# A change to a kernel

A Trainium2 kernel in raw Bass. Each change is traced through the code before it is run; then its result is given, and at the end why.

## The inputs

From the reference program:

~~~python
kernel_name = 'mk_prb_d2_jaxref_r8_1ea637'
~~~

The reference program's inputs, by name, type and shape:

~~~text
L0_attn_input_tensor: float32 [8, 512, 128]
L0_attn_in_proj_w: float32 [512, 128]
L0_attn_conv_w: float32 [256, 4]
L0_attn_conv_b: float32 [256]
L0_attn_x_proj_w: float32 [40, 256]
L0_attn_dt_proj_w: float32 [256, 8]
L0_attn_dt_proj_b: float32 [256]
L0_attn_A_log: float32 [256, 16]
L0_attn_D_skip: float32 [256]
L0_attn_out_proj_w: float32 [128, 256]
L0_attn_ln0_g: float32 [128]
L0_attn_ln0_b: float32 [128]
L0_attn_q_w: float32 [128, 128]
L0_attn_q_b: float32 [128]
L0_attn_k_w: float32 [128, 128]
L0_attn_k_b: float32 [128]
L0_attn_w_g: float32 [128, 1]
L0_attn_proj_w: float32 [128, 128]
L0_attn_proj_b: float32 [128]
L0_attn_fl_w: float32 [128, 128]
L0_attn_fl_b: float32 [128]
L0_attn_lni_g: float32 [128]
L0_attn_lni_b: float32 [128]
L0_attn_ln1_g: float32 [128]
L0_attn_ln1_b: float32 [128]
L0_attn_d1_w: float32 [512, 128]
L0_attn_d1_b: float32 [512]
L0_attn_d2_w: float32 [128, 512]
L0_attn_d2_b: float32 [128]
L0_attn_ln2_g: float32 [128]
L0_attn_ln2_b: float32 [128]
L0_ffn_W1: float32 [8, 128, 512]
L0_ffn_b1: float32 [8, 512]
L0_ffn_W2: float32 [8, 512, 128]
L0_ffn_b2: float32 [8, 128]
L0_ffn_Wr: float32 [128, 8]
L0_ffn_br: float32 [8]
L0_ffn_gamma: float32 [128]
L0_ffn_beta: float32 [128]
L1_attn_wq: float32 [1024, 128]
L1_attn_bq: float32 [1024]
L1_attn_wk: float32 [1024, 128]
L1_attn_bk: float32 [1024]
L1_attn_wv: float32 [1024, 128]
L1_attn_bv: float32 [1024]
L1_attn_wo: float32 [128, 1024]
L1_attn_bo: float32 [128]
L1_ffn_Wg: float32 [128, 8]
L1_ffn_bg: float32 [8]
L1_ffn_W1: float32 [8, 128, 512]
L1_ffn_W2: float32 [8, 512, 128]
L1_ffn_W3: float32 [8, 128, 512]
~~~

## The kernel

This version passes the check below. Parts that the changes do not touch are left out, as marked.

~~~python
from contextlib import ExitStack
import numpy as np
import concourse.bass as bass
from concourse import mybir
ALU = mybir.AluOpType
ACT = mybir.ActivationFunctionType
AX = mybir.AxisListType
F32 = mybir.dt.float32
BF16 = mybir.dt.bfloat16
U32 = mybir.dt.uint32
I32 = mybir.dt.int32
B, S, D = 8, 512, 128
P = 128
TILES = S // P
INNER = 2 * D
HALVES = INNER // P
STATES = 16
RANK = D // 16
TAPS = 4
PAD = TAPS - 1
HEADS, DK = 16, 64
PAIRS = HEADS // 2
EXPERTS = 8
HID = 4 * D
CHUNKS = HID // P
PICKS = 2
MOE_ROWS = P
MOE_TILES = (S * PICKS + EXPERTS * (MOE_ROWS - 1)) // MOE_ROWS
SLOTS = 3
# ... lines 30 to 42 left out
for _name, _n in (("in_res", INNER), ("x_bc", HALVES * 96), ("x_dt", HALVES * RANK),
                  ("out_proj", HALVES * D), ("q", D), ("k", D), ("proj", D), ("fl", D), ("d1", HID),
                  ("d2", CHUNKS * D), ("router", EXPERTS), ("gate", EXPERTS),
                  ("wq", HEADS * DK), ("wk", HEADS * DK),
                  ("wv", HEADS * DK), ("wo", PAIRS * D)):
    WEIGHTS[_name] = (sum(n for _, n in WEIGHTS.values()), _n)
N_WEIGHTS = sum(n for _, n in WEIGHTS.values())
class Signal:
    def __init__(self, ctx, nc, name, per, unit=1, lead=2):
        self.sem, self.per, self.unit, self.lead = ctx.enter_context(nc.semaphore(name)), per, unit, lead
    def at(self, b, k=None):
        k = self.per if k is None else k
        return b * (self.per * self.unit) + (self.lead * self.per + k) * self.unit
    def head_start(self, engine):
        engine.sem_inc(self.sem, self.lead * self.per * self.unit)
class Part:
    def __init__(self, signal, base, per):
        self.whole, self.sem, self.base, self.per = signal, signal.sem, base, per
    def at(self, b, k=None):
        return self.whole.at(b, self.base + (self.per if k is None else k))
# ... lines 63 to 68 stand in the diff
        self.centred, self.square, self.stats = centred, square, stats
        self.by_pe = Signal(ctx, nc, f"{name}_mean_var_spread", 3 if stats is not None else 1)
        self.s_mean, self.s_var, self.s_spread = (Part(self.by_pe, k, 1) for k in range(3))
        self.by_dve = Signal(ctx, nc, f"{name}_centred_root", 2 + ROOT_OPS if stats is not None else 1)
        self.s_centred, self.s_root = Part(self.by_dve, 0, 1), Part(self.by_dve, 1, 1 + ROOT_OPS)
        self.s_square = Signal(ctx, nc, f"{name}_square", 1)
def build(nc, xT, weights, vecs, conv_rows, dt_w, a_log, moe, experts,
          row_biases, cos, sin, identity, causal, row_of, in_u_w, outT):
    ctx = ExitStack()
    with ctx:
        def sb(name, shape, dt=F32):
            return ctx.enter_context(nc.sbuf_tensor(name, shape, dt))
        def signal(name, per=1, unit=1):
            return Signal(ctx, nc, name, per, unit)
        W = sb("W", [P, N_WEIGHTS])
        V_ = sb("V_", [P, N_VECS])
        def w(name, lo=0, n=P):
            at = WEIGHTS[name][0] + lo
            return W[:, at:at + n]
        def vec(name, k=0):
            at = VECS[name][0] + k
            return V_[:, at:at + 1]
# ... lines 91 to 93 left out
        MW = sb("MW", [P, SLOTS, MOE_COLS])
        XG = sb("XG", [P, MOE_TILES, D])
        XGT = sb("XGT", [P, MOE_TILES, MOE_ROWS])
# ... lines 97 to 115 left out
        avg = sb("avg", [P, P])
        ones = sb("ones", [P, P])
        wg_cols = sb("wg_cols", [P, P])
        X = sb("X", [P, S])
        XN = sb("XN", [P, PAD + S])
        xn = XN[:, PAD:PAD + S]
        US = sb("US", [P, HALVES, S])
        SR = sb("SR", [P, HALVES, S])
        DELTA = sb("DELTA", [P, HALVES, S])
        DU = sb("DU", [P, HALVES, S])
        DA = sb("DA", [P, 2, HALVES, S])
        D1 = sb("D1", [P, HALVES, S])
        HS = sb("HS", [P, HALVES, S])
        HC = sb("HC", [P, 2, HALVES, S])
        Y = sb("Y", [P, HALVES, S])
# ... lines 131 to 136 left out
        XNB = sb("XNB", [P, S])
        X2 = sb("X2", [P, S])
        XN2 = sb("XN2", [P, S])
        EW = sb("EW", [P, PICKS, EXPERT_COLS])
        REG = sb("REG", [P, 20, S])
        def reg(k):
            return REG[:, k, :]
        CX, CSQ, CR, H, QP, KP, Q, KN, LNI = (reg(k) for k in range(9))
# ... lines 145 to 151 stand in the diff
        PR = REG[:, 14:16, :]
        PT = REG[:, 16:18, :]
        O, OT = reg(18), reg(19)
        gate_s = sb("gate_s", [P, TILES, 64])
        YS, OUT = YG[:, 0, :, :], X3
        picked_rows = (XW, XTOK)
        HH = HC[:, :, :, :].rearrange("p a h s -> p (a h) s")
        ROT3 = sb("ROT3", [P, S])
        small = sb("small", [P, 64])
        stats = sb("stats", [P, 8, 3, 3 * TILES])
# ... lines 162 to 165 left out
        x_rows = nc.dram_tensor("x_rows", (MOE_TILES * MOE_ROWS, D), F32).ap()
        y_rows = nc.dram_tensor("y_rows", (MOE_TILES * MOE_ROWS, D), F32).ap()
        FB, FC, FM = (ctx.enter_context(nc.psum_tensor(n, [P, S], F32)) for n in ("FB", "FC", "FM"))
        G = [ctx.enter_context(nc.psum_tensor(f"G{k}", [P, S], F32)) for k in range(5)]
        n_loads, n_late = 16 * 10, 16 * 3
# ... lines 171 to 176 stand in the diff
        x_in = signal("x_in", 1, 16)
        xb_in = signal("xb_in", 1, 16)
        ew_in = [signal(f"ew_in{k}", 1, 16) for k in range(PICKS)]
        out_st = signal("out_st", 1, 16)
# ... lines 181 to 184 left out
        r_silu = signal("r_silu", 2)
        dt_mm, bc_mm = signal("dt_mm"), signal("bc_mm")
        dt_copy = signal("dt_copy")
        bc_split = signal("bc_split", 6)
        dp_mm = signal("dp_mm", 2)
        soft = signal("soft", 4)
        relu_d = signal("relu_d", 2)
# ... lines 192 to 203 left out
        m0_d = signal("m0_d")
# ... lines 205 to 209 left out
        qk_root = signal("qk_root", 2 + ROOT_OPS)
# ... lines 211 to 214 left out
        gu_d = signal("gu_d", 2 + ROOT_OPS + 1)
        g_act = signal("g_act")
        gk_d = signal("gk_d")
        proj_mm = signal("proj_mm")
        lni_d = signal("lni_d", 2)
# ... lines 220 to 226 stand in the diff
        l0a_d = signal("l0a_d", 3)
        xm_d = signal("xm_d", 2)
        lg_mm = signal("lg_mm")
        rt_d = signal("rt_d", 10)
# ... lines 231 to 234 left out
        e1_mm, e1_gelu = signal("e1_mm", PICKS * CHUNKS), signal("e1_gelu", PICKS * CHUNKS)
# ... lines 236 to 256 left out
        wo_mm = signal("wo_mm", PAIRS)
# ... lines 258 to 261 left out
        xtok_mm, xtok_c = signal("xtok_mm"), signal("xtok_c")
        pick_d = signal("pick_d", 3)
        rank_mm = signal("rank_mm")
        place_d = signal("place_d", 12)
        xw_d = signal("xw_d", PICKS)
        sc_in = Signal(ctx, nc, "sc_in", PICKS * TILES, 16, lead=0)
# ... lines 268 to 270 left out
        TURNS = -(-MOE_TILES // TILES)
        xt_mm, xt_copy = signal("xt_mm", TURNS), signal("xt_copy", TURNS)
        ug_mm = signal("ug_mm", MOE_TILES)
# ... lines 274 to 276 left out
        dn_mm = signal("dn_mm", MOE_TILES)
        yo_copy = signal("yo_copy", MOE_TILES)
        yo_st = [signal(f"yo_st{k}", MOE_TILES // SLOTS, 16) for k in range(SLOTS)]
        yg_in = Signal(ctx, nc, "yg_in", PICKS * TILES, 16, lead=0)
        ys_d = signal("ys_d")
# ... lines 282 to 291 stand in the diff
        g_stats = stats[:, 7, :, 0:1]
# ... lines 293 to 299 stand in the diff
                  gk_d, lni_d, hsm_d, m1_d, h2_d, m2_d, l0a_d, xm_d, rt_d, wb_d, yf_d, l0f_d, x2_d, xn2_d, rot_d,
                  nm_d, rec_d, o_d, x3_d, gt_d, pick_d, place_d, sx_d, hh_d, out_d] + [n.by_dve for n in norms]
        by_pool = [du_d, skip_y, y_add, y_gate, xnb_d, rope_d, xw_d, ys_d]
        by_sp = [x_in, xb_in, *ew_in, out_st, idx_rd, swap_in, tile_rd, *mw_in, xg_in, *yo_st]
# ... lines 304 to 311 left out
            PHASE_1 += [("t", u) for u in range(t_share(p), t_share(p + 1))]
            if p in X_AFTER:
                PHASE_1.append(("x", X_AFTER[p]))
# ... lines 315 to 321 stand in the diff
                ("mean_i", "b", FM, (ni.s_centred, 1)), ("ss", "b", FM, (qk_root, 2)),
# ... lines 323 to 333 stand in the diff
                ("up3", "b", FB, (e1_gelu, 4)), ("down0", "b", FM, (yf_d, 4)), ("up4", "b", FC, (e1_gelu, 5)),
                ("up5", "b", FB, (e1_gelu, 6)), ("up6", "b", FC, (e1_gelu, 7)), ("up7", "b", FB, (e1_gelu, 8)),
                ("down1", "b", FM, (yf_d, 5)), ("mean_f", "b", FB, (nf.s_centred, 1)), ("var_f", "b", FC, (nf.s_root, 1)),
                ("spread_f", "b", FB, (l0f_d, 1)), ("mean_n", "b", FC, (nx.s_centred, 1)),
                ("var_n", "b", FB, (nx.s_root, 1)), ("spread_n", "b", FC, (xn2_d, 1))):
            F_USES[key] = (of, bank, read)
        F_BANK = {key: bank for key, (of, bank, read) in F_USES.items()}
        n1.key, n0.key, ni.key, n_1.key, n_2.key, nf.key, nx.key = "x0i12fn"
# ... lines 342 to 350 left out
        RING = [G[0], G[1], FM]
        V_BANK = [G[2], G[3], G[0], FM]
# ... lines 353 to 496 left out
            sp.wait_ge(out_st.sem, out_st.at(B - 1))
        @block.tensor
        def _(pe):
# ... lines 500 to 506 stand in the diff
                    s = b if b is not None else f - 1
                    if F_BANK[key] is FM:
                        pe.wait_ge(p_exp.sem, p_exp.at(s - 1))
                    else:
                        pe.wait_ge(hc_mul.sem, hc_mul.at(s))
                else:
                    of, (read, k) = before
                    pe.wait_ge(read.sem, read.at(b if of == "b" else f, k))
                return F_BANK[key]
            def mean(n, of, b, f):
                out = bank("mean_" + n.key, b, f)
                pe.wait_ge(n.ready.sem, n.ready.at(of))
                pe.matmul(out[:, :], avg[:, :], n.x, start=True, stop=True).then_inc(n.s_mean.sem, 1)
            def token_sums(out, col, x, weights):
                for t in range(TILES):
                    mm = pe.matmul(out[:, col + t:col + t + 1], x[:, t * P:(t + 1) * P], weights[:, 0:1], start=True, stop=True)
                return mm
            def spread(out, columns, t0=0):
                for t in range(TILES):
                    mm = pe.matmul(out[:, t * P:(t + 1) * P], columns[:, t0 + t:t0 + t + 1].to_broadcast([P, P]), ident[:, :],
                                   start=True, stop=True)
                return mm
            def var(n, of, b, f):
                out = bank("var_" + n.key, b, f)
                pe.wait_ge(n.s_square.sem, n.s_square.at(of))
                token_sums(out, 0, n.square, avg).then_inc(n.s_var.sem, 1)
            def spread_root(n, of, b, f):
                out = bank("spread_" + n.key, b, f)
                pe.wait_ge(n.s_root.sem, n.s_root.at(of))
                spread(out, n.stats[:, 1, :]).then_inc(n.s_spread.sem, 1)
            def front_start(f, p, b):
# ... lines 538 to 543 left out
                elif p in (3, 4):
# ... lines 545 to 547 left out
                    for tap in range(TAPS):
                        mm = pe.matmul(out[:, :], conv_w[:, tap, h * P:(h + 1) * P], XN[:, tap:tap + S],
                                       start=tap == 0, stop=tap == TAPS - 1)
                    mm.then_inc(u_mm.sem, 1)
# ... lines 552 to 555 left out
                elif p == 7:
                    out = bank("bc", b, f)
                    pe.wait_ge(u_silu.sem, u_silu.at(f))
                    for h in range(HALVES):
                        mm = pe.matmul(out[0:96, :], w("x_bc", h * 96, 96), US[:, h, :], start=h == 0, stop=h == 1)
                    mm.then_inc(bc_mm.sem, 1)
                elif p == 8:
                    out = bank("dt", b, f)
                    for h in range(HALVES):
                        mm = pe.matmul(out[0:RANK, :], w("x_dt", h * RANK, RANK), US[:, h, :], start=h == 0, stop=h == 1)
                    mm.then_inc(dt_mm.sem, 1)
                elif p in (9, 10):
                    out = bank(f"dp{p - 9}", b, f)
                    pe.wait_ge(dt_copy.sem, dt_copy.at(f))
                    pe.matmul(out[:, :], dt_lhs[:, (p - 9) * P:(p - 8) * P], DT, start=True, stop=True).then_inc(dp_mm.sem, 1)
            def front_b(b, n, filtered=None):
                if n:
                    pe.wait_ge(db_mul.sem, db_mul.at(b, n))
                else:
                    pe.wait_ge(bc_split.sem, bc_split.at(b))
                    if filtered is not None:
                        pe.wait_ge(nx.s_root.sem, nx.s_root.at(filtered, 1))
                pe.matmul(FB[:, :], pick[:, n, :], S3[:, :], start=True, stop=True).then_inc(b_mm.sem, 1)
            def front_c(b, n, filtered=None):
# ... lines 580 to 583 left out
                pe.matmul(FC[:, :], pick[:, STATES + n, :], S3[:, :], start=True, stop=True).then_inc(c_mm.sem, 1)
            def filter_step(b, p, f):
                if p == -1:
                    out = bank("mamba", b, f)
                    pe.wait_ge(y_gate.sem, y_gate.at(b))
# ... lines 589 to 596 stand in the diff
                    pe.matmul(out[0:1, 16:16 + EXPERTS], small[:, 0:1], w("router", 0, EXPERTS), start=True, stop=True).then_inc(lg_mm.sem, 1)
                    var(n0, b, b, f)
                elif p == 2:
                    spread_root(n0, b, b, f)
                elif p == 3:
                    q_bank, k_bank = bank("q", b, f), bank("k", b, f)
                    pe.wait_ge(h_d.sem, h_d.at(b))
                    pe.matmul(q_bank[:, :], w("q"), H, start=True, stop=True).then_inc(q_mm.sem, 1)
                    pe.matmul(k_bank[:, :], w("k"), H, start=True, stop=True).then_inc(k_mm.sem, 1)
                    mean(ni, b, b, f)
                elif p == 4:
                    out = bank("ss", b, f)
# ... lines 609 to 611 left out
                    token_sums(out, TILES, M1, ones)
                    pe.wait_ge(ni.s_square.sem, ni.s_square.at(b))
                    token_sums(out, 2 * TILES, CSQ, avg).then_inc(qk_ss_mm.sem, 1)
                elif p == 5:
                    pe.wait_ge(qk_root.sem, qk_root.at(b))
                    for k, (key, done) in enumerate((("spread_q", qs_mm), ("spread_k", ks_mm), ("spread_i", is_mm))):
                        out = bank(key, b, f)
                        spread(out, qk_stats[:, 1, :], k * TILES).then_inc(done.sem, 1)
                elif p == 6:
                    out = bank("wb", b, f)
                    pe.wait_ge(rt_d.sem, rt_d.at(b, 10))
                    pe.matmul(out[:, 0:2], ones[0:1, :], small[0:1, 40:42], start=True, stop=True).then_inc(wb_mm.sem, 1)
                    out = bank("qw", b, f)
                    pe.wait_ge(q_gelu.sem, q_gelu.at(b))
                    pe.matmul(out[:, :], wg_cols[:, :], Q, start=True, stop=True).then_inc(qw_mm.sem, 1)
                elif p == 7:
                    out = bank("proj", b, f)
                    pe.wait_ge(gk_d.sem, gk_d.at(b))
                    pe.matmul(out[:, :], w("proj"), GK, start=True, stop=True).then_inc(proj_mm.sem, 1)
                elif p == 8:
# ... lines 632 to 639 stand in the diff
                    spread_root({11: n_1, 17: n_2, 25: nf, 28: nx}[p], b, b, f)
# ... lines 641 to 648 stand in the diff
                            pe.wait_ge(d1_gelu.sem, d1_gelu.at(b, c + 1))
                            pe.matmul(out[:, :], w("d2", c * D), F1[:, c, :], start=c == 0, stop=False)
                elif p == 14:
                    for c in range(2, CHUNKS):
                        pe.wait_ge(d1_gelu.sem, d1_gelu.at(b, c + 1))
                        mm = pe.matmul(F_BANK["d2"][:, :], w("d2", c * D), F1[:, c, :], start=False, stop=c == CHUNKS - 1)
                    mm.then_inc(d2_mm.sem, 1)
# ... lines 656 to 668 left out
            def expert_up(b, k, c0, f):
                pe.wait_ge(ew_in[k].sem, ew_in[k].at(b))
                for c in (c0, c0 + 1):
                    out = bank(f"up{k * CHUNKS + c}", b, f)
                    pe.matmul(out[:, :], EW[:, k, c * P:(c + 1) * P], XNB[:, :], start=True, stop=True).then_inc(e1_mm.sem, 1)
            def expert_down(b, k, c0, f):
                out = bank(f"down{k}", b, f) if c0 == 0 else F_BANK[f"down{k}"]
                for c in (c0, c0 + 1):
                    pe.wait_ge(e1_gelu.sem, e1_gelu.at(b, k * CHUNKS + c + 1))
                    mm = pe.matmul(out[:, :], EW[:, k, HID + c * D:HID + (c + 1) * D], F1[:, c, :],
                                   start=c == 0, stop=c == CHUNKS - 1)
                mm.then_inc(e2_mm.sem, 1)
            def turn_rows(b, g, bank):
                pe.wait_ge(xg_in.sem, xg_in.at(b))
                tiles = range(g * TILES, min((g + 1) * TILES, MOE_TILES))
                for k, i in enumerate(tiles):
                    mm = pe.transpose(bank[:, k * P:(k + 1) * P], XG[:, i, :], ident[:, :])
                mm.then_inc(xt_mm.sem, 1)
# ... lines 687 to 690 left out
            def up_gate(b, i):
# ... lines 692 to 696 left out
                for half in range(2):
                    for c in range(CHUNKS):
                        at = half * HID + c * P
                        mm = pe.matmul(G[g + half][:, c * P:(c + 1) * P], MW[:, i % SLOTS, at:at + P], XGT[:, i, :], start=True, stop=True)
                mm.then_inc(ug_mm.sem, 1)
            def down(b, i):
# ... lines 703 to 707 left out
                for c in range(CHUNKS):
                    mm = pe.matmul(G[4][:, 0:D], HH[:, i % 4, c * P:(c + 1) * P], MW[:, i % SLOTS, 2 * HID + c * D:2 * HID + (c + 1) * D],
                                   start=c == 0, stop=c == CHUNKS - 1, skip_group_check=True)
                mm.then_inc(dn_mm.sem, 1)
            def give_back(b, bank):
                pe.wait_ge(ys_d.sem, ys_d.at(b))
                for t in range(TILES):
                    mm = pe.transpose(bank[:, t * P:(t + 1) * P], YS[:, t, :], ident[:, :])
                mm.then_inc(yt_mm.sem, 1)
            def rank(b):
# ... lines 718 to 725 left out
                for t in range(TILES):
                    mm = pe.matmul(G[4][:, rows_at + width:rows_at + width + EXPERTS], ones_bf[:, :], picked[:, t * EXPERTS:(t + 1) * EXPERTS],
                                   start=t == 0, stop=t == TILES - 1, skip_group_check=True)
                mm.then_inc(rank_mm.sem, 1)
            def gate(b):
                pe.wait_ge(yo_copy.sem, yo_copy.at(b - 1))
                pe.wait_ge(xn2_d.sem, xn2_d.at(b))
                for t in range(TILES):
                    mm = pe.matmul(G[4][:, t * 8:(t + 1) * 8], XN2[:, t * P:(t + 1) * P], w("gate", 0, EXPERTS), start=True, stop=True)
# ... lines 735 to 743 left out
            def rows_out(b):
                n = 2 * TILES
                pe.wait_ge(v_copy.sem, v_copy.at(b, n + 1 - len(V_BANK)))
                for t in range(TILES):
                    mm = pe.transpose(V_BANK[n % len(V_BANK)][:, t * P:(t + 1) * P], XN2[:, t * P:(t + 1) * P], ident[:, :])
# ... lines 749 to 756 left out
            def project(b, m):
                j, name = m // 2, ("wq", "wk")[m % 2]
                bank = take(b, ("proj", m))
                pe.matmul(bank[:, :], w(name, j * P), XN2[:, :], start=True, stop=True).then_inc(pj_mm.sem, 1)
            def score(b, n):
# ... lines 762 to 764 left out
                bank = take(b, ("score", n))
# ... lines 766 to 770 left out
            def turn(b, n):
# ... lines 772 to 775 left out
                for c in range(t + 1):
                    mm = pe.transpose(G[2][:, c * P:(c + 1) * P], PR[:, n % 2, c * P:(c + 1) * P], ident[:, :])
                mm.then_inc(pt_mm.sem, 1)
            def weigh_values(b, n):
# ... lines 780 to 785 left out
                for c in range(t + 1):
                    mm = pe.matmul(G[3][:, col:col + DK], PT[:, n % 2, c * P:(c + 1) * P],
                                   V[:, c, j * P + h * DK:j * P + (h + 1) * DK], start=c == 0, stop=c == t)
                mm.then_inc(pv_mm.sem, 1)
            def turn_out(b, j):
                pe.wait_ge(o_d.sem, o_d.at(b, j + 1))
                bank = take(b, ("out", j))
                for t in range(TILES):
                    mm = pe.transpose(bank[:, t * P:(t + 1) * P], O[:, t * P:(t + 1) * P], ident[:, :])
# ... lines 795 to 851 left out
            def front(b):
                for p in range(12):
                    front_start(b, p, None)
                for n in range(STATES):
                    front_b(b, n)
# ... lines 857 to 863 stand in the diff
        @block.scalar
        def _(act):
            for s in by_act:
# ... lines 867 to 873 stand in the diff
            def front_start(f, p, b):
                if p == 0:
                    act.wait_ge(dp_mm.sem, dp_mm.at(f - 1))
                    square(n1, f)
                elif p in (3, 4):
# ... lines 879 to 882 left out
                    act.activation(US[:, h, :], F_BANK[f"u{h}"][:, :], ACT.Silu, bias=vec("conv_b", h)).then_inc(u_silu.sem, 1)
                elif p in (5, 6):
                    h = p - 5
                    act.wait_ge(r_mm.sem, r_mm.at(f, h + 1))
                    act.activation(SR[:, h, :], F_BANK[f"r{h}"][:, :], ACT.Silu).then_inc(r_silu.sem, 1)
                elif p in (9, 10):
# ... lines 889 to 892 left out
                    act.activation(D1[:, h, :], F_BANK[f"dp{h}"][:, :], ACT.Abs, bias=vec("dt_b", h)).then_inc(soft.sem, 1)
                    if h == 1:
                        act.wait_ge(soft.sem, soft.at(f, 2))
                        act.activation(D1[:, :, :], D1[:, :, :], ACT.Exp, scale=-1.0).then_inc(soft.sem, 1)
# ... lines 897 to 899 left out
            def front_step(b, n, halves=(0, 1)):
# ... lines 901 to 904 left out
                for h in halves:
                    act.activation(DA[:, n % 2, h, 1:S], DELTA[:, h, 1:S], ACT.Exp,
                                   scale=a_neg[:, h, n:n + 1]).then_inc(da_exp.sem, 1)
            def filter_step(b, p, f):
                if p == 0:
                    act.wait_ge(wo_mm.sem, wo_mm.at(b - 1))
                    square(n0, b)
                elif p == 3:
                    act.wait_ge(q_mm.sem, q_mm.at(b))
                    act.activation(TMP, F_BANK["q"][:, :], ACT.Square, bias=vec("q_b")).then_inc(qsq_d.sem, 1)
                    act.wait_ge(k_mm.sem, k_mm.at(b))
                    act.activation(M1, F_BANK["k"][:, :], ACT.Square, bias=vec("k_b")).then_inc(ksq_d.sem, 1)
# ... lines 917 to 928 left out
                    act.activation(YF, F_BANK["qw"][:, :], ACT.Square, accum_out=small[:, 43:44]).then_inc(g_act.sem, 1)
# ... lines 930 to 997 left out
            def copy_out(b, j):
                act.wait_ge(ot_mm.sem, ot_mm.at(b, j + 1))
                if j:
                    act.wait_ge(wo_mm.sem, wo_mm.at(b, j))
                act.activation(OT, ring_bank[("out", j)][:, :], ACT.Identity, bias=vec("bv", j)).then_inc(ot_copy.sem, 1)
# ... lines 1003 to 1038 left out
                    front_step(b, n)
            laps(act, front, phase_1, phase_2)
        @block.vector
        def _(dve):
# ... lines 1043 to 1049 stand in the diff
            dve.tensor_copy(ident_bf[:, :], ident[:, :]).then_inc(s_made, 1)
            dve.tensor_copy(causal_bf[:, :], causal_f).then_inc(s_made, 1)
            dve.memset(ones_bf[:, :], 1.0).then_inc(s_made, 1)
            dve.tensor_scalar(lower_bf[:, :], causal_f, 0.0, None, ALU.is_lt).then_inc(s_made, 1)
            dve.memset(REG[:, 0:4, :], 0.0).then_inc(s_rows, 1)
            dve.tensor_copy(pick[:, :, :], row_of_sb[:, :].unsqueeze(2).to_broadcast([96, 2 * STATES, P])).then_inc(s_made, 1)
# ... lines 1056 to 1061 stand in the diff
                x, y, xyy = stats[:, 0, :], stats[:, 1, :], stats[:, 2, :]
                dve.wait_ge(done.sem, done.at(b, k))
                dve.tensor_scalar(y.bitcast(I32), x.bitcast(I32), -0.5, ROOT_GUESS, ALU.mult, ALU.add).then_inc(done.sem, 1)
                for step in range(ROOT_STEPS):
# ... lines 1066 to 1072 left out
            def centre(n, b):
                dve.wait_ge(n.s_mean.sem, n.s_mean.at(b))
                dve.tensor_tensor(n.centred, n.x, F_BANK["mean_" + n.key][:, :], ALU.subtract).then_inc(n.s_centred.sem, 1)
            def root(n, b):
                dve.wait_ge(n.s_var.sem, n.s_var.at(b))
                dve.tensor_scalar(n.stats[:, 0, :], F_BANK["var_" + n.key][:, 0:TILES], n.eps, None, ALU.add).then_inc(n.s_root.sem, 1)
                inverse_root(b, n.stats, n.s_root, 1)
            def affine(n, b, out, gain, bias, done):
                dve.wait_ge(n.s_spread.sem, n.s_spread.at(b))
                dve.scalar_tensor_tensor(out, n.centred, gain, F_BANK["spread_" + n.key][:, :], ALU.mult, ALU.mult).then_inc(done.sem, 1)
                dve.wait_ge(done.sem, done.at(b, 1))
                dve.tensor_scalar(out, out, bias, None, ALU.add).then_inc(done.sem, 1)
            def front_start(f, p, b):
# ... lines 1086 to 1091 left out
                elif p == 2:
                    dve.wait_ge(n1.s_spread.sem, n1.s_spread.at(f))
                    dve.tensor_tensor(xn, xn, F_BANK["spread_x"][:, :], ALU.mult).then_inc(xn_done.sem, 1)
                elif p == 7:
# ... lines 1096 to 1098 left out
                    dve.tensor_copy(S3[:, :], out[0:96, :]).then_inc(bc_split.sem, 1)
                    dve.wait_ge(bc_split.sem, bc_split.at(f, 1))
                    dve.tensor_tensor(R1, out[0:96, :], S3[:, :], ALU.subtract).then_inc(bc_split.sem, 1)
                    dve.wait_ge(bc_split.sem, bc_split.at(f, 2))
                    dve.tensor_copy(S3B[:, :], R1).then_inc(bc_split.sem, 1)
                    dve.wait_ge(bc_split.sem, bc_split.at(f, 3))
                    dve.tensor_tensor(R1[64:96, :], R1[64:96, :], S3B[64:96, :], ALU.subtract).then_inc(bc_split.sem, 1)
                    dve.tensor_copy(S3[32:64, :], S3B[32:64, :]).then_inc(bc_split.sem, 1)
                    dve.wait_ge(bc_split.sem, bc_split.at(f, 5))
                    dve.tensor_copy(S3[64:96, :], R1[64:96, :]).then_inc(bc_split.sem, 1)
                elif p == 8:
                    dve.wait_ge(bc_split.sem, bc_split.at(f))
                    dve.wait_ge(dt_mm.sem, dt_mm.at(f))
                    dve.tensor_copy(DT, F_BANK["dt"][0:RANK, :]).then_inc(dt_copy.sem, 1)
# ... lines 1113 to 1119 left out
            def softplus_relu(b, h):
                dve.wait_ge(soft.sem, soft.at(b, h + 1))
                dve.tensor_scalar(HS[:, h, :], F_BANK[f"dp{h}"][:, :], vec("dt_b", h), 0.0, ALU.add, ALU.max).then_inc(relu_d.sem, 1)
            def softplus(b):
# ... lines 1124 to 1128 left out
                dve.scalar_tensor_tensor(D1[:, :, :], DELTA[:, :, :], -1.0, D1[:, :, :], ALU.add, ALU.subtract).then_inc(wide_d.sem, 1)
            def softplus_sum(b):
                dve.wait_ge(wide_d.sem, wide_d.at(b, 2))
                dve.wait_ge(relu_d.sem, relu_d.at(b))
                dve.tensor_tensor(HS[:, :, :], HS[:, :, :], D1[:, :, :], ALU.subtract).then_inc(wide_d.sem, 1)
# ... lines 1134 to 1137 left out
            def front_step(b, n, part):
                if part == 0:
# ... lines 1140 to 1142 left out
                    dve.tensor_tensor(D1[:, :, :], DU[:, :, :], FB[:, :].unsqueeze(1).to_broadcast([P, HALVES, S]), ALU.mult).then_inc(db_mul.sem, 1)
# ... lines 1144 to 1148 left out
                else:
# ... lines 1150 to 1152 left out
                        dve.wait_ge(y_add.sem, y_add.at(b, n - 1))
                    elif n == 0:
                        dve.wait_ge(y_add.sem, y_add.at(b - 1))
                        dve.wait_ge(dn_mm.sem, dn_mm.at(b - 2))
# ... lines 1157 to 1169 stand in the diff
                elif p == 1:
                    root(n0, b)
                    dve.wait_ge(lg_mm.sem, lg_mm.at(b))
                    dve.tensor_tensor(small[0:1, 8:16], F_BANK["var_0"][0:1, 16:24], row_bias[0:1, 0:8], ALU.add).then_inc(rt_d.sem, 1)
                    dve.wait_ge(rt_d.sem, rt_d.at(b, 1))
                    dve.tensor_reduce(small[0:1, 4:5], small[0:1, 8:16], AX.X, ALU.max).then_inc(rt_d.sem, 1)
                    dve.wait_ge(rt_d.sem, rt_d.at(b, 2))
                    dve.tensor_scalar(small[0:1, 5:6], small[0:1, 4:5], -1.0, None, ALU.mult).then_inc(rt_d.sem, 1)
                elif p == 2:
                    affine(n0, b, H, vec("ln0_g"), vec("ln0_b"), h_d)
                elif p == 3:
                    dve.wait_ge(qsq_d.sem, qsq_d.at(b))
                    dve.tensor_scalar(QP, F_BANK["q"][:, :], vec("q_b"), None, ALU.add).then_inc(qp_d.sem, 1)
                    dve.wait_ge(ksq_d.sem, ksq_d.at(b))
                    dve.tensor_scalar(KP, F_BANK["k"][:, :], vec("k_b"), None, ALU.add).then_inc(kp_d.sem, 1)
                    centre(ni, b)
                    dve.wait_ge(rt_act.sem, rt_act.at(b, 1))
                    dve.reciprocal(small[0:1, 3:4], small[0:1, 6:7]).then_inc(rt_d.sem, 1)
                    dve.wait_ge(rt_d.sem, rt_d.at(b, 4))
                    dve.tensor_scalar(small[0:1, 48:56], small[0:1, 16:24], small[0:1, 3:4], None, ALU.mult).then_inc(rt_d.sem, 1)
# ... lines 1190 to 1192 left out
                    dve.max(small[0:1, 24:32], small[0:1, 48:56]).then_inc(rt_d.sem, 1)
                    dve.wait_ge(rt_d.sem, rt_d.at(b, 6))
                    dve.sem_inc(dve_passed, 1)
                    dve.max_index(pick_i[0:1, :], small[0:1, 24:32], small[0:1, 48:56]).then_inc(rt_d.sem, 1)
                    dve.tensor_scalar(small[0:1, 7:8], small[0:1, 24:25], -1.0, None, ALU.mult).then_inc(rt_d.sem, 1)
                elif p == 4:
                    dve.wait_ge(qk_ss_mm.sem, qk_ss_mm.at(b))
                    out = F_BANK["ss"]
                    dve.tensor_scalar(qk_stats[:, 0, 0:2 * TILES], out[:, 0:2 * TILES], TINY, None, ALU.max).then_inc(qk_root.sem, 1)
                    dve.tensor_scalar(qk_stats[:, 0, 2 * TILES:], out[:, 2 * TILES:3 * TILES], ni.eps, None, ALU.add).then_inc(qk_root.sem, 1)
                    inverse_root(b, qk_stats, qk_root, 2)
                    dve.wait_ge(rt_act.sem, rt_act.at(b, 2))
                    dve.reciprocal(small[0:1, 37:38], small[0:1, 36:37]).then_inc(rt_d.sem, 1)
                    dve.wait_ge(rt_d.sem, rt_d.at(b, 9))
                    dve.tensor_scalar(small[0:1, 40:42], small[0:1, 38:40], small[0:1, 37:38], None, ALU.mult).then_inc(rt_d.sem, 1)
                elif p == 5:
                    dve.wait_ge(qp_d.sem, qp_d.at(b))
                    dve.wait_ge(qs_mm.sem, qs_mm.at(b))
                    dve.tensor_tensor(CR, QP, F_BANK["spread_q"][:, :], ALU.mult).then_inc(qn_d.sem, 1)
                    dve.wait_ge(kp_d.sem, kp_d.at(b))
                    dve.wait_ge(ks_mm.sem, ks_mm.at(b))
                    dve.tensor_tensor(KN, KP, F_BANK["spread_k"][:, :], ALU.mult).then_inc(kn_d.sem, 1)
                    dve.wait_ge(is_mm.sem, is_mm.at(b))
                    dve.scalar_tensor_tensor(LNI, CX, vec("lni_g"), F_BANK["spread_i"][:, :], ALU.mult, ALU.mult).then_inc(lni_d.sem, 1)
                    dve.wait_ge(lni_d.sem, lni_d.at(b, 1))
                    dve.tensor_scalar(LNI, LNI, vec("lni_b"), None, ALU.add).then_inc(lni_d.sem, 1)
                elif p == 6:
# ... lines 1220 to 1226 stand in the diff
                    inverse_root(b, g_stats, gu_d, 2)
                    dve.wait_ge(gu_d.sem, gu_d.at(b, 2 + ROOT_OPS))
                    dve.tensor_scalar(small[:, 47:48], small[:, 42:43], float(D) ** -0.5, g_stats[:, 1, :], ALU.mult, ALU.mult).then_inc(gu_d.sem, 1)
                    dve.wait_ge(gu_d.sem, gu_d.at(b))
                    dve.wait_ge(kn_d.sem, kn_d.at(b))
                    dve.tensor_scalar(GK, KN, small[:, 47:48], None, ALU.mult).then_inc(gk_d.sem, 1)
                elif p == 7:
                    dve.wait_ge(lni_d.sem, lni_d.at(b))
                    dve.wait_ge(proj_mm.sem, proj_mm.at(b))
# ... lines 1236 to 1251 stand in the diff
                    dve.wait_ge(xb_in.sem, xb_in.at(b))
                    dve.wait_ge(l0a_d.sem, l0a_d.at(b, 2))
                    dve.tensor_tensor(L0A, L0A, XB, ALU.add).then_inc(l0a_d.sem, 1)
                    w0, w1 = small[:, 32:33], small[:, 33:34]
# ... lines 1256 to 1259 left out
                    dve.tensor_scalar(small[:, 34:35], EW[:, 0, at:at + 1], w0, None, ALU.mult).then_inc(yf_d.sem, 1)
                    dve.wait_ge(yf_d.sem, yf_d.at(b, 1))
                    dve.scalar_tensor_tensor(small[:, 35:36], EW[:, 1, at:at + 1], w1, small[:, 34:35], ALU.mult, ALU.add).then_inc(yf_d.sem, 1)
                    dve.wait_ge(yf_d.sem, yf_d.at(b, 2))
                    dve.tensor_scalar(YF, XNB[:, :], small[:, 35:36], None, ALU.add).then_inc(yf_d.sem, 1)
                elif p in (20, 22):
# ... lines 1266 to 1268 left out
                    dve.scalar_tensor_tensor(YF, F_BANK["down0"][:, :], small[:, 32 + k:33 + k], YF, ALU.mult, ALU.add).then_inc(yf_d.sem, 1)
                elif p == 25:
                    affine(nf, b, YF, vec("gamma"), vec("beta"), l0f_d)
# ... lines 1272 to 1274 left out
                elif p == 28:
                    dve.wait_ge(nx.s_spread.sem, nx.s_spread.at(b))
                    dve.tensor_tensor(XN2[:, :], nx.centred, F_BANK["spread_n"][:, :], ALU.mult).then_inc(xn2_d.sem, 1)
            def token_use(b, i, following):
# ... lines 1279 to 1281 left out
                if i >= 4:
                    dve.wait_ge(dn_mm.sem, dn_mm.at(b, i - 3))
# ... lines 1284 to 1287 left out
            def give_back(b, bank):
                dve.wait_ge(yt_mm.sem, yt_mm.at(b))
                dve.wait_ge(x3_d.sem, x3_d.at(b))
                dve.tensor_tensor(OUT[:, :], X3[:, :], bank[:, :], ALU.add).then_inc(out_d.sem, 1)
            def gate_top(b):
# ... lines 1293 to 1295 left out
                dve.tensor_tensor(gs[:, :, 0:8], G[4][:, 0:32].rearrange("p (t e) -> p t e", e=8),
                                  row_bias[:, 8:16].unsqueeze(1).to_broadcast([P, TILES, 8]), ALU.add).then_inc(gt_d.sem, 1)
# ... lines 1298 to 1389 left out
            def attention_end(b, following):
                dve.wait_ge(out_st.sem, out_st.at(b - 1))
                dve.wait_ge(wo_mm.sem, wo_mm.at(b))
                dve.scalar_tensor_tensor(X3[:, :], G[4][:, :], vec("bo"), X2[:, :], ALU.add, ALU.add).then_inc(x3_d.sem, 1)
# ... lines 1394 to 1427 left out
                        front_step(b, n, part)
            def late():
                dve.wait_ge(s_late, n_late)
# ... lines 1431 to 1437 stand in the diff
        @block.gpsimd
        def _(pool):
            for s in by_pool:
                s.head_start(pool)
            pool.wait_ge(s_const, n_loads)
            pool.tensor_tensor(conv_w[:, TAPS - 1, :], conv_w[:, TAPS - 1, :], in_u, ALU.mult).then_inc(s_made, 1)
            def front_skip(b):
# ... lines 1445 to 1447 left out
                for h in range(HALVES):
                    pool.tensor_scalar(Y[:, h, :], US[:, h, :], vec("D_skip", h), None, ALU.mult).then_inc(skip_y.sem, 1)
# ... lines 1450 to 1453 left out
            def front_copy(b):
# ... lines 1455 to 1457 left out
                pool.tensor_copy(XNB[:, :], xn).then_inc(xnb_d.sem, 1)
# ... lines 1459 to 1465 left out
            def front_end(b):
                pool.wait_ge(y_add.sem, y_add.at(b))
                pool.wait_ge(r_silu.sem, r_silu.at(b))
# ... lines 1469 to 1546 left out
def lay_out(inputs):
# ... lines 1548 to 1553 left out
    bc = x_w[:, RANK:]
# ... lines 1555 to 1605 left out
~~~

## The check

Each version is built for the chip and then run in the instruction-level simulator with its race detector on. The run must end, and the outputs must be finite and agree with the reference within bounds. A version can fail by a data race, a semaphore race, a deadlock, NaN or inf, wrong values, a read of memory that it has not written, or a refusal by the build. The simulator fills memory that was never written with NaN and refuses most reads of bytes that still belong to an earlier tile.

## Change 1, to the kernel above

~~~diff
--- before.py
+++ after.py
@@ -63,6 +63,14 @@
 ROOT_STEPS = 3
 ROOT_OPS = 1 + 3 * ROOT_STEPS
 ROOT_GUESS = float(0x5f3759df)
+class CentredNorm:
+    def __init__(self, ctx, nc, name, x, ready, eps, square, stats):
+        self.centred, self.s_centred, self.eps, self.square, self.stats = x, ready, eps, square, stats
+        self.by_pe = Signal(ctx, nc, f"{name}_var_spread", 2)
+        self.s_var, self.s_spread = (Part(self.by_pe, k, 1) for k in range(2))
+        self.by_dve = Signal(ctx, nc, f"{name}_root", 1 + ROOT_OPS)
+        self.s_root = Part(self.by_dve, 0, 1 + ROOT_OPS)
+        self.s_square = Signal(ctx, nc, f"{name}_square", 1)
 class Norm:
     def __init__(self, ctx, nc, name, x, ready, eps, centred, square, stats):
         self.x, self.ready, self.eps = x, ready, eps
@@ -145,7 +153,6 @@
         GK, M1, H2 = reg(9), reg(10), reg(11)
         F1 = REG[:, 12:16, :]
         L0A, XB, YF, TMP = (reg(k) for k in range(16, 20))
-        M2, M0 = QP, LNI
         V = REG[:, 0:8, :].rearrange("p (t h) s -> p t (h s)", t=TILES)
         ROT, ROT2 = reg(8), reg(9)
         QK = REG[:, 10:14, :].rearrange("p (r a) s -> p r a s", r=2)
@@ -171,6 +178,7 @@
         dve_passed, pool_passed, sp_passed = (ctx.enter_context(nc.semaphore(f"{e}_passed")) for e in ("dve", "pool", "sp"))
         s_const = ctx.enter_context(nc.semaphore("const_loaded"))
         s_late = ctx.enter_context(nc.semaphore("late_const_loaded"))
+        MADE = 25
         s_rows = ctx.enter_context(nc.semaphore("rows_cleared"))
         s_made = ctx.enter_context(nc.semaphore("const_made"))
         s_alog = ctx.enter_context(nc.semaphore("alog_exp"))
@@ -220,7 +228,9 @@
         hsm_d = signal("hsm_d")
         fl_mm = signal("fl_mm")
         m1_d = signal("m1_d")
-        h2_d = signal("h2_d", 2)
+        h2_d = signal("h2_d", 3)
+        h2_mean = signal("h2_mean")
+        s_bias = ctx.enter_context(nc.semaphore("bias_means"))
         d1_mm, d1_gelu = signal("d1_mm", CHUNKS), signal("d1_gelu", CHUNKS)
         d2_mm = signal("d2_mm")
         m2_d = signal("m2_d")
@@ -282,10 +292,10 @@
         yt_mm = signal("yt_mm")
         out_d = signal("out_d")
         n1 = Norm(ctx, nc, "norm_x", X[:, :], x_in, 1e-5, xn, FT[:, :], stats[:, 0, :, 0:TILES])
-        n0 = Norm(ctx, nc, "norm_0", M0, m0_d, 1e-12, CX, CSQ, stats[:, 1, :, 0:TILES])
+        n0 = CentredNorm(ctx, nc, "norm_0", CX, m0_d, 1e-12, CSQ, stats[:, 1, :, 0:TILES])
         ni = Norm(ctx, nc, "norm_i", H, h_d, 1e-12, CX, CSQ, None)
-        n_1 = Norm(ctx, nc, "norm_1", M1, m1_d, 1e-12, CX, CSQ, stats[:, 2, :, 0:TILES])
-        n_2 = Norm(ctx, nc, "norm_2", M2, m2_d, 1e-12, CX, CSQ, stats[:, 3, :, 0:TILES])
+        n_1 = CentredNorm(ctx, nc, "norm_1", CX, m1_d, 1e-12, CSQ, stats[:, 2, :, 0:TILES])
+        n_2 = CentredNorm(ctx, nc, "norm_2", CX, m2_d, 1e-12, CSQ, stats[:, 3, :, 0:TILES])
         nf = Norm(ctx, nc, "norm_f", YF, yf_d, 1e-5, CX, CSQ, stats[:, 4, :, 0:TILES])
         nx = Norm(ctx, nc, "norm_x2", X2[:, :], x2_d, 1e-5, CX, CSQ, stats[:, 5, :, 0:TILES])
         qk_stats = stats[:, 6, :, :]
@@ -293,7 +303,7 @@
         norms = (n1, n0, ni, n_1, n_2, nf, nx)
         by_pe = [u_mm, r_mm, dt_mm, bc_mm, dp_mm, b_mm, c_mm, m_mm, q_mm, k_mm, qk_ss_mm, qs_mm, ks_mm, is_mm, qw_mm, proj_mm, fl_mm,
                  d1_mm, d2_mm, lg_mm, wb_mm, e1_mm, e2_mm, v_mm, pj_mm, sc_mm, pt_mm, pv_mm, ot_mm, wo_mm, gl_mm,
-                 xtok_mm, rank_mm, xt_mm, ug_mm, dn_mm, yt_mm] + [n.by_pe for n in norms]
+                 xtok_mm, rank_mm, xt_mm, ug_mm, dn_mm, yt_mm, h2_mean] + [n.by_pe for n in norms]
         by_act = [biased, u_silu, r_silu, soft, da_exp, qsq_d, ksq_d, q_gelu, g_act, d1_gelu, rt_act,
                   e1_gelu, v_copy, p_exp, pt_copy, ot_copy, gt_act, sl_act, xtok_c, xt_copy, yo_copy] + [n.s_square for n in norms]
         by_dve = [qk_root, kn_d, qp_d, kp_d, xn_done, dt_copy, bc_split, relu_d, delta_d, wide_d, db_mul, scan_d, hc_mul, m0_d, h_d, qn_d, gu_d,
@@ -315,7 +325,6 @@
         F_USES = {}
         for key, of, bank, read in (
                 ("mean_x", "f", FM, (n1.s_centred, 1)), ("mamba", "b", FC, (m0_d, 1)),
-                ("mean_0", "b", FB, (n0.s_centred, 1)),
                 ("var_x", "f", FM, (n1.s_root, 1)), ("var_0", "b", FC, (rt_d, 1)),
                 ("spread_x", "f", FM, (xn_done, 1)), ("spread_0", "b", FB, (h_d, 1)),
                 ("u0", "f", FM, (u_silu, 1)), ("q", "b", FC, (qp_d, 1)), ("k", "b", FB, (kp_d, 1)),
@@ -323,11 +332,11 @@
                 ("spread_q", "b", FC, (qn_d, 1)), ("spread_k", "b", FB, (kn_d, 1)), ("spread_i", "b", FM, (lni_d, 1)),
                 ("qw", "b", FC, (g_act, 1)), ("wb", "b", FB, (wb_d, 1)), ("u1", "f", FM, (u_silu, 2)),
                 ("proj", "b", FB, (hsm_d, 1)), ("r0", "f", FM, (r_silu, 1)), ("fl", "b", FC, (m1_d, 1)),
-                ("r1", "f", FM, (r_silu, 2)), ("mean_1", "b", FB, (n_1.s_centred, 1)),
+                ("r1", "f", FM, (r_silu, 2)),
                 ("var_1", "b", FC, (n_1.s_root, 1)), ("bc", "f", FM, (bc_split, 2)), ("spread_1", "b", FB, (h2_d, 1)),
-                ("dt", "f", FM, (dt_copy, 1)), ("d1_0", "b", FB, (d1_gelu, 1)), ("d1_1", "b", FC, (d1_gelu, 2)),
+                ("dt", "f", FM, (dt_copy, 1)), ("d1_0", "b", FB, (d1_gelu, 1)), ("d1_1", "b", FC, (d1_gelu, 2)), ("mean_h", "b", FM, (h2_d, 3)),
                 ("d1_2", "b", FB, (d1_gelu, 3)), ("d1_3", "b", FC, (d1_gelu, 4)), ("d2", "b", FM, (m2_d, 1)),
-                ("mean_2", "b", FB, (n_2.s_centred, 1)), ("dp0", "f", FM, (relu_d, 1)), ("var_2", "b", FC, (n_2.s_root, 1)),
+                ("dp0", "f", FM, (relu_d, 1)), ("var_2", "b", FC, (n_2.s_root, 1)),
                 ("dp1", "f", FM, (relu_d, 2)),
                 ("spread_2", "b", FB, (l0a_d, 1)),
                 ("up0", "b", FC, (e1_gelu, 1)), ("up1", "b", FB, (e1_gelu, 2)), ("up2", "b", FC, (e1_gelu, 3)),
@@ -500,7 +509,11 @@
             for s in by_pe:
                 s.head_start(pe)
             pe.wait_ge(s_const, n_loads)
-            pe.wait_ge(s_made, 15)
+            pe.wait_ge(s_bias, 1)
+            for k, name in enumerate(("fl_b", "d2_b")):
+                mm = pe.matmul(FB[:, k:k + 1], avg[:, :], vec(name), start=True, stop=True)
+            mm.then_inc(s_bias, 1)
+            pe.wait_ge(s_made, MADE)
             def bank(key, b, f):
                 before = read_before(key, ("b" if b is not None else "") + ("f" if f is not None else ""))
                 if before is None:
@@ -589,8 +602,6 @@
                     for h in range(HALVES):
                         mm = pe.matmul(out[:, :], w("out_proj", h * D), Y[:, h, :], start=h == 0, stop=h == 1)
                     mm.then_inc(m_mm.sem, 1)
-                elif p == 0:
-                    mean(n0, b, b, f)
                 elif p == 1:
                     out = bank("var_0", b, f)
                     pe.wait_ge(xm_d.sem, xm_d.at(b))
@@ -632,8 +643,8 @@
                     out = bank("fl", b, f)
                     pe.wait_ge(hsm_d.sem, hsm_d.at(b))
                     pe.matmul(out[:, :], w("fl"), TMP, start=True, stop=True).then_inc(fl_mm.sem, 1)
-                elif p in (9, 15, 23, 26):
-                    mean({9: n_1, 15: n_2, 23: nf, 26: nx}[p], b, b, f)
+                elif p in (23, 26):
+                    mean({23: nf, 26: nx}[p], b, b, f)
                 elif p in (10, 16, 24, 27):
                     var({10: n_1, 16: n_2, 24: nf, 27: nx}[p], b, b, f)
                 elif p in (11, 17, 25, 28):
@@ -641,8 +652,11 @@
                 elif p in (12, 13):
                     for c in (2 * (p - 12), 2 * (p - 12) + 1):
                         out = bank(f"d1_{c}", b, f)
-                        pe.wait_ge(h2_d.sem, h2_d.at(b))
+                        pe.wait_ge(h2_d.sem, h2_d.at(b, 2))
                         pe.matmul(out[:, :], w("d1", c * P), H2, start=True, stop=True).then_inc(d1_mm.sem, 1)
+                    if p == 12:
+                        out = bank("mean_h", b, f)
+                        pe.matmul(out[:, :], avg[:, :], H2, start=True, stop=True).then_inc(h2_mean.sem, 1)
                     if p == 13:
                         out = bank("d2", b, f)
                         for c in range(2):
@@ -857,7 +871,7 @@
                     front_c(b, n)
             def late():
                 pe.wait_ge(s_late, n_late)
-                pe.wait_ge(s_made, 17)
+                pe.wait_ge(s_made, MADE + 2)
             def finish(t):
                 give_back(t, G[0])
             laps(pe, front, phase_1, phase_2, late, finish)
@@ -867,7 +881,7 @@
                 s.head_start(act)
             act.wait_ge(s_const, n_loads)
             act.activation(a_neg[:, :, :], a_neg[:, :, :], ACT.Exp).then_inc(s_alog, 1)
-            act.wait_ge(s_made, 15)
+            act.wait_ge(s_made, MADE)
             def square(n, b):
                 act.wait_ge(n.s_centred.sem, n.s_centred.at(b))
                 act.activation(n.square, n.centred, ACT.Square).then_inc(n.s_square.sem, 1)
@@ -1043,7 +1057,7 @@
             for s in by_dve:
                 s.head_start(dve)
             dve.wait_ge(s_const, n_loads)
-            dve.memset(avg[:, :], 1.0 / P).then_inc(s_made, 1)
+            dve.memset(avg[:, :], 1.0 / P).then_inc(s_bias, 1)
             dve.memset(ones[:, :], 1.0).then_inc(s_made, 1)
             dve.memset(XN[:, 0:PAD], 0.0).then_inc(s_made, 1)
             dve.memset(DA[:, :, :, 0:1], 0.0).then_inc(s_made, 1)
@@ -1056,6 +1070,16 @@
             dve.tensor_copy(wg_cols[:, :], vec("w_g").to_broadcast([P, P])).then_inc(s_made, 1)
             for tap in range(TAPS - 1):
                 dve.tensor_tensor(conv_w[:, tap, :], conv_w[:, tap, :], in_u, ALU.mult).then_inc(s_made, 1)
+            for n, (name, chunks) in enumerate((("out_proj", HALVES), ("fl", 1), ("d2", CHUNKS))):
+                cols, sums = w(name, 0, chunks * D).rearrange("p (c d) -> p c d", d=D), small[:, 8 * n:8 * n + chunks]
+                dve.tensor_reduce(sums, cols, AX.X, ALU.add).then_inc(s_made, 1)
+                dve.wait_ge(s_made, 14 + 3 * n)
+                dve.tensor_scalar(sums, sums, 1.0 / D, None, ALU.mult).then_inc(s_made, 1)
+                dve.wait_ge(s_made, 15 + 3 * n)
+                dve.tensor_tensor(cols, cols, sums.unsqueeze(2).to_broadcast([P, chunks, D]), ALU.subtract).then_inc(s_made, 1)
+            dve.wait_ge(s_bias, 2)
+            for k, name in enumerate(("fl_b", "d2_b")):
+                dve.tensor_tensor(vec(name), vec(name), FB[:, k:k + 1], ALU.subtract).then_inc(s_made, 1)
             dve.wait_ge(s_alog, 1)
             dve.tensor_scalar(a_neg[:, :, :], a_neg[:, :, :], -1.0, None, ALU.mult).then_inc(s_made, 1)
             def inverse_root(b, stats, done, k):
@@ -1157,13 +1181,11 @@
                     dve.tensor_tensor(HC[:, n % 2, :, :], HS[:, :, :], FC[:, :].unsqueeze(1).to_broadcast([P, HALVES, S]), ALU.mult).then_inc(hc_mul.sem, 1)
             def filter_step(b, p, f):
                 if p == -1:
+                    dve.wait_ge(wo_mm.sem, wo_mm.at(b - 1))
                     dve.wait_ge(xnb_d.sem, xnb_d.at(b))
                     dve.wait_ge(m_mm.sem, m_mm.at(b))
-                    dve.tensor_tensor(M0, XNB[:, :], F_BANK["mamba"][:, :], ALU.add).then_inc(m0_d.sem, 1)
+                    dve.tensor_tensor(CX, XNB[:, :], F_BANK["mamba"][:, :], ALU.add).then_inc(m0_d.sem, 1)
                 elif p == 0:
-                    dve.wait_ge(wo_mm.sem, wo_mm.at(b - 1))
-                    dve.wait_ge(m0_d.sem, m0_d.at(b))
-                    centre(n0, b)
                     dve.tensor_reduce(small[:, 1:2], XNB[:, :], AX.X, ALU.add).then_inc(xm_d.sem, 1)
                     dve.wait_ge(xm_d.sem, xm_d.at(b, 1))
                     dve.tensor_scalar(small[:, 0:1], small[:, 1:2], 1.0 / S, None, ALU.mult).then_inc(xm_d.sem, 1)
@@ -1220,7 +1242,7 @@
                     dve.wait_ge(wb_mm.sem, wb_mm.at(b))
                     dve.tensor_copy(small[:, 32:34], F_BANK["wb"][:, 0:2]).then_inc(wb_d.sem, 1)
                     dve.wait_ge(qw_mm.sem, qw_mm.at(b))
-                    dve.tensor_tensor_reduce(out=CX, in0=Q, in1=F_BANK["qw"][:, :], scale=1.0, scalar=0.0, op0=ALU.mult, op1=ALU.add,
+                    dve.tensor_tensor_reduce(out=M1, in0=Q, in1=F_BANK["qw"][:, :], scale=1.0, scalar=0.0, op0=ALU.mult, op1=ALU.add,
                                              accum_out=small[:, 42:43]).then_inc(gu_d.sem, 1)
                     dve.wait_ge(g_act.sem, g_act.at(b))
                     dve.tensor_scalar(g_stats[:, 0, :], small[:, 43:44], 1.0 / D, TINY, ALU.mult, ALU.max).then_inc(gu_d.sem, 1)
@@ -1236,16 +1258,20 @@
                     dve.scalar_tensor_tensor(TMP, F_BANK["proj"][:, :], vec("proj_b"), LNI, ALU.add, ALU.mult).then_inc(hsm_d.sem, 1)
                 elif p == 8:
                     dve.wait_ge(fl_mm.sem, fl_mm.at(b))
-                    dve.scalar_tensor_tensor(M1, F_BANK["fl"][:, :], vec("fl_b"), H, ALU.add, ALU.add).then_inc(m1_d.sem, 1)
-                elif p in (9, 15, 23, 26):
-                    centre({9: n_1, 15: n_2, 23: nf, 26: nx}[p], b)
+                    dve.scalar_tensor_tensor(CX, F_BANK["fl"][:, :], vec("fl_b"), CX, ALU.add, ALU.add).then_inc(m1_d.sem, 1)
+                elif p in (23, 26):
+                    centre({23: nf, 26: nx}[p], b)
+                elif p == 12:
+                    dve.wait_ge(h2_mean.sem, h2_mean.at(b))
+                    dve.tensor_tensor(M1, H2, F_BANK["mean_h"][:, :], ALU.subtract).then_inc(h2_d.sem, 1)
                 elif p in (10, 16, 24, 27):
                     root({10: n_1, 16: n_2, 24: nf, 27: nx}[p], b)
                 elif p == 11:
                     affine(n_1, b, H2, vec("ln1_g"), vec("ln1_b"), h2_d)
                 elif p == 14:
                     dve.wait_ge(d2_mm.sem, d2_mm.at(b))
-                    dve.scalar_tensor_tensor(M2, F_BANK["d2"][:, :], vec("d2_b"), H2, ALU.add, ALU.add).then_inc(m2_d.sem, 1)
+                    dve.wait_ge(h2_d.sem, h2_d.at(b))
+                    dve.scalar_tensor_tensor(CX, F_BANK["d2"][:, :], vec("d2_b"), M1, ALU.add, ALU.add).then_inc(m2_d.sem, 1)
                 elif p == 17:
                     affine(n_2, b, L0A, vec("ln2_g"), vec("ln2_b"), l0a_d)
                 elif p == 18:
@@ -1431,7 +1457,7 @@
                 q_w, q_b = w("wq", 0, HEADS * DK), V_[:, VECS["bq"][0]:VECS["bq"][0] + PAIRS]
                 dve.tensor_scalar(q_w, q_w, DK ** -0.5, None, ALU.mult).then_inc(s_made, 1)
                 dve.tensor_scalar(q_b, q_b, DK ** -0.5, None, ALU.mult).then_inc(s_made, 1)
-                dve.wait_ge(s_made, 17)
+                dve.wait_ge(s_made, MADE + 2)
             def finish(t):
                 give_back(t, G[0])
             laps(dve, front, phase_1, phase_2, late, finish)
~~~

### Trace

1. The diff, hunk by hunk.
- New class `CentredNorm`: `by_pe` of 2, `by_dve` of 1+ROOT_OPS, `s_square`; `s_centred` is the `ready` signal.
- `M2, M0` aliases (reg 4 or so, reg 8) go.
- `MADE = 25`; `h2_d` has 3 per lap; new `h2_mean` and `s_bias`.
- n0, n_1, n_2 become centred norms on `CX`; `h2_mean` joins `by_pe`.
- `F_USES`: `mean_0`, `mean_1`, `mean_2` go (all FB); `mean_h` (FM) comes.
- PE prologue: two one-column matmuls into FB, counted by `s_bias`. The PE means at p 0, 9, 15 go; p 12 gains `mean_h`.
- The waits 15 and 17 become MADE and MADE+2.
- DVE prologue: `out_proj`, `fl`, `d2` have row means subtracted, using `small`; `fl_b`, `d2_b` are centred from FB.
- DVE p -1, 0, 6, 8, 12, 14: writes move to CX and M1, and the `wo_mm` wait moves up.

2. Does `s_made` really reach 25? DVE without avg: ones 1, XN 2, DA 3, ident_bf 4, causal_bf 5, ones_bf 6, lower_bf 7, pick 8, wg_cols 9, three conv taps 12. Pool adds one: 13. Loop n=0: reduce 14, scale 15, subtract 16. n=1: 17, 18, 19. n=2: 20, 21, 22. Two biases 24, `a_neg` 25. The old sum was 8+1+1+3+1+1 = 15, which agrees with the old constant. Late adds two: 27.

3. Can a wait inside the loop be met by the wrong increments? `dve.wait_ge(s_made, 14 + 3 * n)` at n=0 comes after 13 DVE increments and one Pool one are issued, 14 in all, so 14 needs every one of them. At n=2, 20 is again the whole issued sum. The value 15+3n likewise. Each read of `sums` therefore follows its write, which matters because the Trainium skill (VectorE) says program order alone does not make a same-engine read-after-write safe.

4. Startup cycle? PE: `s_const`, `s_bias >= 1` (the avg memset, early on DVE), matmuls, `s_bias` 2, then MADE. DVE waits `s_bias` 2, then `s_alog` from ACT, which ACT raises before its own MADE wait. Nothing points back. `s_bias` 1 can only come from DVE because PE's increment follows its wait.

5. FB at startup: `mm.then_inc(s_bias, 1)` sits on the second matmul; the Trainium skill (TensorE) says matmuls complete in order, so column 0 is there too. The second start clears bits of the bank, not data, and neither column accumulates. DVE's in-place write of `vec("fl_b")` follows the matmul's read. PE's next FB use is after MADE, which counts both DVE reads. Closed.

6. Are the operands there? `w("out_proj")`, `w("fl")`, `w("d2")` and the biases are read after `s_const`. Which columns the late DMAs carry is in lines left out; the printed late block names only wq and bq. This stays a residue. `small` columns 0:2, 8:9, 16:20 are written before being read. ACT writes `small` only after MADE.

7. Algebra. `out_proj` is [P, HALVES, D] and the reduction runs over d, the output channel, so the product has zero channel mean. `XNB` is copied from `xn`, which is X centred times a per-token factor, so it is centred as well. Hence `CX = XNB + mamba` is M0 minus its mean. `d2` is [P, CHUNKS, D], likewise per chunk; `fl` has one chunk. The matmul with avg gives each bias's mean on every partition. All three norms are blind to a mean shift, and the values match up to rounding.

8. Does CX still hold H minus its mean at p 8? It is written by `centre(ni, b)` at p 3 and read at p 5 for LNI. The old overwrite at p 6 now goes to M1. So `fl + fl_b + CX` is the centred M1. In place is elementwise on the same addresses. ACT's `ni` square read of CX is ordered by `ni.s_square`, then `qk_ss_mm`, which DVE waited for at p 4. Sound.

9. M1 at p 6: ACT wrote it (`ksq_d`, waited at p 3), PE summed it (`qk_ss_mm`, waited at p 4). Free. At p 12 M1 becomes `H2 - mean_h`; at p 14 it is read after `h2_d.at(b)`, which is now all three. M1 is reg 10, F1 is 12 to 15, so the gelu outputs do not touch it.

10. `mean_h` on FM: the list order is dt, d1_0, d1_1, mean_h, d1_2, d1_3, d2. PE at p 12 issues c=0, c=1, then `mean_h`; its bank waits `dt_copy`, or `lni_d` with no front. `d2` at p 13 then waits `h2_d` 3. DVE raises 3 at p 12 after `h2_mean`, which PE issued at p 12. The d1 matmuls wait `h2_d.at(b, 2)`, raised by `affine`, so no loop forms. The matmul's H2 is complete at that value too.

11. FB after the removals: `spread_0` becomes the first "b" use, so it waits `hc_mul.at(b)`; that follows the last `db_mul`, the reader of FB. `spread_1` follows proj (`hsm_d`), `spread_2` follows d1_2 (`d1_gelu` 3). FC: `var_0` after mamba (`m0_d`). All have their readers.

12. The earlier CX write: CX is reg 0, part of V of the previous lap. `dve.wait_ge(wo_mm.sem, wo_mm.at(b - 1))` now stands before the write at p -1, and the last wo needs all weighed values, so V is no longer read. Could the earlier wait lock? That needs DVE attention work of b-1 placed between p -1 and p 0. The lap order is left out, but filter steps use FM and FC banks gated on `p_exp.at(b-1)` and `hc_mul`, which puts attention of b-1 in the phase before. No printed line shows a cycle.

13. First lap: `REG[:, 0:4, :]` is zeroed for `s_rows`; its reader is unseen. The old CX write was gated by `m0_d` and PE's mean of it, adding no outside wait beyond `m_mm` and `xnb_d`, which the new write keeps. No worsening shows.

14. p 0's `tensor_reduce` of XNB keeps the `xnb_d` wait from p -1. `square(n0)` waits `m0_d`, and `centred` is CX. At p 14 the CX write follows `n_1`'s square through var, root and spread, and its affine through DVE's waits on `h2_d`. `n.x` and `n.ready` are used only by `mean` and `centre`, now called for neither centred norm.

15. Operands: each new VectorE instruction has at most one PSUM input, and SBUF inputs start at partition 0. Two more semaphores are taken of the 256 on the core, of which some are reserved.

16. Weighing: counts, banks and algebra agree. The riskiest new access is the CX write at p -1 over the old V, closed by the moved `wo_mm` wait; the residue is the unseen lap order and load split. The forecast is a pass.

Verdict before the run: it passes the check (chance of passing: 77 in 100).

### Result

The version passed the check. It also gave the right result on a Trainium2 chip.

## Why change 1 passed

A near version failed with a semaphore race:

~~~text
SemaphoreRace: PE (I-1549) waits for semaphore $106 const_made >= 1, which can be met by DVE (I-8770) (incremented it to 1) and also by DVE (I-8770) (incremented it to 1), DVE (I-8771) (incremented it to 2), DVE (I-8772) (incremented it to 3), DVE (I-8773) (incremented it to 4), DVE (I-8774) (incremented it to 5), DVE (I-8775) (incremented it to 6), DVE (I-8776) (incremented it to 7), DVE (I-8777) (incremented it to 8), DVE (I-8779) (incremented it to 9), DVE (I-8780) (incremented it to 10), DVE (I-8781) (incremented it to 11), DVE (I-8782) (incremented it to 13): on hardware the wait may pass after either.
~~~

From that version to this one (the hunks that bear on the fault; one other is left out):

~~~diff
--- before.py
+++ after.py
@@ -179,5 +179,5 @@
         s_const = ctx.enter_context(nc.semaphore("const_loaded"))
         s_late = ctx.enter_context(nc.semaphore("late_const_loaded"))
-        MADE = 26
+        MADE = 25
         s_rows = ctx.enter_context(nc.semaphore("rows_cleared"))
         s_made = ctx.enter_context(nc.semaphore("const_made"))
@@ -510,5 +510,5 @@
                 s.head_start(pe)
             pe.wait_ge(s_const, n_loads)
-            pe.wait_ge(s_made, 1)
+            pe.wait_ge(s_bias, 1)
             for k, name in enumerate(("fl_b", "d2_b")):
                 mm = pe.matmul(FB[:, k:k + 1], avg[:, :], vec(name), start=True, stop=True)
@@ -1058,5 +1058,5 @@
                 s.head_start(dve)
             dve.wait_ge(s_const, n_loads)
-            dve.memset(avg[:, :], 1.0 / P).then_inc(s_made, 1)
+            dve.memset(avg[:, :], 1.0 / P).then_inc(s_bias, 1)
             dve.memset(ones[:, :], 1.0).then_inc(s_made, 1)
             dve.memset(XN[:, 0:PAD], 0.0).then_inc(s_made, 1)
@@ -1074,9 +1074,9 @@
                 cols, sums = w(name, 0, chunks * D).rearrange("p (c d) -> p c d", d=D), small[:, 8 * n:8 * n + chunks]
                 dve.tensor_reduce(sums, cols, AX.X, ALU.add).then_inc(s_made, 1)
+                dve.wait_ge(s_made, 14 + 3 * n)
+                dve.tensor_scalar(sums, sums, 1.0 / D, None, ALU.mult).then_inc(s_made, 1)
                 dve.wait_ge(s_made, 15 + 3 * n)
-                dve.tensor_scalar(sums, sums, 1.0 / D, None, ALU.mult).then_inc(s_made, 1)
-                dve.wait_ge(s_made, 16 + 3 * n)
                 dve.tensor_tensor(cols, cols, sums.unsqueeze(2).to_broadcast([P, chunks, D]), ALU.subtract).then_inc(s_made, 1)
-            dve.wait_ge(s_bias, 1)
+            dve.wait_ge(s_bias, 2)
             for k, name in enumerate(("fl_b", "d2_b")):
                 dve.tensor_tensor(vec(name), vec(name), FB[:, k:k + 1], ALU.subtract).then_inc(s_made, 1)
~~~

The easiest place to break is PE's early read of `avg`. `s_made` is raised by DVE and also by Pool's `pool.tensor_tensor(conv_w[:, TAPS - 1, :], ...)`, two engines that nothing orders. The rule, from the message: a wait that different increments can meet may pass after either.

The near version counted the `avg` memset on that semaphore and had `pe.wait_ge(s_made, 1)`. Its message refuses that wait. It lists only DVE increments, I-8770 to 1 up to I-8781 to 11 and I-8782 to 13. The missing 12 is likely Pool's; likewise, had Pool come first, 1 would not have meant that `avg` was written.

Here the memset raises `s_bias`, and `pe.wait_ge(s_bias, 1)` has one possible source, since PE's own increment follows that wait. `dve.wait_ge(s_bias, 2)` then needs both increments.

The remaining `s_made` waits take full sums. DVE issues 12 and Pool 1 before the loop, so 14 + 3n and 15 + 3n name every increment issued so far, and MADE is 13 + 9 + 2 + 1 = 25. Moving the memset off `s_made` lowers each by one, from 26, 15 + 3n and 16 + 3n. The earlier kernel waited for the full 15.

The trace in hindsight. Step 4 decided it: `s_bias` 1 "can only come from DVE". Steps 2 and 3 recount correctly to 25, 14 + 3n and 15 + 3n.

Step 13 leaves out one wait: the old CX write also stood behind `wo_mm.at(b - 1)`, which the new one keeps at p -1. In the first lap, which the step is about, PE's head start already meets that wait, so its conclusion stands.

Steps 6, 12 and 13 rested on left-out lines: the load split, the lap order and the reader of `s_rows`. The pass settles for this build that no deadlock or race was found there. Step 16 ranked the CX write as riskiest; the near run broke at the startup wait on `const_made`.

To carry over. When startup work adds an early wait on a semaphore that two engines raise, check whether the awaited value is the sum of all increments issued by then; a partial count is safe where each increment that it leaves out is ordered after the wait or after the increments that it counts.
